# A change to a kernel

A Trainium2 kernel in raw Bass. Each change is traced through the code before it is run; then its result is given, and at the end why.

## The inputs

From the reference program:

~~~python
kernel_name = 'mk_flamingo_gated_d1_seqx_r4_0e168e'
~~~

The reference program's inputs, by name, type and shape:

~~~text
x: float32 [4, 1024, 256]
ctx_1024: float32 [4, 77, 256]
mask_BxS2_if1: int32 [4, 77]
g_xattn: float32 [1]
g_ffn: float32 [1]
L0_xattn_Wq: float32 [256, 256]
L0_xattn_Wk: float32 [256, 256]
L0_xattn_Wv: float32 [256, 256]
L0_xattn_Wo: float32 [256, 256]
L0_ffn_Wr: float32 [48, 256]
L0_ffn_W1: float32 [48, 4, 256, 256]
L0_ffn_b1: float32 [48, 4, 256]
L0_ffn_W2: float32 [48, 4, 256, 64]
L0_ffn_b2: float32 [48, 4, 64]
~~~

## The kernel

This version passes the check below. Parts that the changes do not touch are left out, as marked.

~~~python
from contextlib import ExitStack
import concourse.bass as bass
from concourse import mybir
F32 = mybir.dt.float32
BF16 = mybir.dt.bfloat16
I32 = mybir.dt.int32
U32 = mybir.dt.uint32
ALU = mybir.AluOpType
ACT = mybir.ActivationFunctionType
AX = mybir.AxisListType
one = bass.ds
P = 128
B, N, D = 4, 1024, 256
NK = 77
H, DK = 16, 16
DV = DK + 1
E, S, M, KO = 48, 4, 256, 64
KC = D // P
TOK = B * N
NT = TOK // P
# ... lines 21 to 23 left out
FLAT = HH * NK
ROWS = 32
RG = P // ROWS
HR = ROWS // DK
WIDE = KC * HR * NK
PV_AT, LG_AT = WIDE, 512 - P
CH = 124
NCH = -(-FLAT // CH)
# ... lines 32 to 37 left out
NG = NT // LT
# ... lines 39 to 44 left out
W = 12
# ... lines 46 to 48 left out
XG = 8
# ... lines 50 to 53 left out
TLAG, SLAG, DLAG, OLAG, GLAG = 1, 2, 3, 4, 5
SETS = NT // 8
# ... lines 56 to 59 left out
EARLY_WARM, CTX_WARM, STEP_WARM = 10, 2, 6
JUMP = 6
ISSUES = 43
STATS_AT = {2: (1,), 3: (2, 3), 4: (4, 5), 5: (6,), 6: (7,)}
FIRST = 6
FOLD = 1 + 2 * SORT
# ... lines 66 to 83 stand in the diff
    n = min(CH, FLAT - a)
    return a, n, a // NK, (a + n - 1) // NK - a // NK + 1
def behind(e, piece):
    return ISSUES * ((S + 1) * (e - W) + piece) // ((S + 1) * (E - W)) + 1
def there(k, lag):
    return not isinstance(k, int) or 0 <= k - lag < NT
def past(t, back):
    return not isinstance(t, int) or t >= back
def apart(eng, s, value):
    value = value if isinstance(value, int) else eng.to_reg(value)
    eng.wait_ge(s["ready"], 1)
# ... lines 95 to 98 left out
def build(nc, x, ctx_in, mask, g_xattn, g_ffn, Wq, Wk, Wv, Wo, Wr, W1, b1, W2, b2, out):
    normed = nc.dram_tensor("normed", [TOK, D], F32, kind="Internal").ap()
    table = nc.dram_tensor("table", [E * NL * CAP, 2], F32, kind="Internal").ap()
    idtab = nc.dram_tensor("idtab", [E * NL * CAP, 1], U32, kind="Internal").ap()
    out_rows = out.rearrange("b n d -> (b n) d")
    with ExitStack() as ctx:
        def sb(name, shape, dt=F32):
# ... lines 106 to 113 stand in the diff
        s = {n: ctx.enter_context(nc.semaphore(n)) for n in names}
        x_in = [ctx.enter_context(nc.semaphore(f"x_in{i}")) for i in range(2 * B + 2)]
        x2_stored = [ctx.enter_context(nc.semaphore(f"x2_stored{i}")) for i in range(2)]
        w_in = [ctx.enter_context(nc.semaphore(f"w_in{i}")) for i in range(W)]
# ... lines 118 to 120 left out
        xall = sb("xall", [P, NT, D])
        proj = sb("proj", [P, 4 * KC * D + B * KC * NCH * 3 * DV])
        wq, wk, wv, wo = (proj[:, i * KC * D:(i + 1) * KC * D].rearrange("p (k n) -> p k n", k=KC) for i in range(4))
        keyroom = sb("keyroom", [P, 4928])
        kblk = keyroom[:, 0:B * KC * HR * NK].rearrange("p (a f) -> p a f", a=B * KC)
        vblk = proj[0:CH, 4 * KC * D:].rearrange("p (b q w) -> p b q w", b=B, q=KC * NCH)
        wrT = sb("wrT", [P, KC, E])
        b1T = sb("b1T", [P, E * S, 2])
        mask_col = sb("mask_col", [NK, B], I32)
        keep_col = sb("keep_col", [NK, B])
        causal = sb("causal", [P, NK], BF16)
        ident = sb("ident", [P, P])
# ... lines 133 to 136 left out
        gate_in = sb("gate_in", [P, 2])
        filler = sb("filler", [1, 4])
        gate = sb("gate", [P, 2])
        xn = sb("xn", [P, 2, D])
        xT = sb("xT", [P, 2, KC, P])
        qT = sb("qT", [P, 2, KC, P])
        prob = sb("prob", [P, 2, H * NK])
        probT = sb("probT", [P, 2, KC * NCH, P])
        early_t, early_p = probT[:].rearrange("p a q t -> p (a q t)"), prob[:].rearrange("p a f -> p (a f)")
        ctx_sb = early_t[0:NK, 0:B * D].rearrange("p (b d) -> p b d", b=B)
        ctxT = early_t[:, B * D:B * D + KC * B * NK].rearrange("p (c n) -> p c n", c=KC)
        lists = sb("lists", [LP, 2, NG, CAP])
# ... lines 149 to 158 stand in the diff
        top = sb("top", [P, 2, H])
        den = sb("den", [P, 2, H])
        o_sb = sb("o_sb", [P, 2, D])
        oT = sb("oT", [P, 2, KC, P])
        x2 = sb("x2", [P, 2, D])
        x2T = sb("x2T", [P, 2, KC, P])
        ln1 = [sb(f"ln1_{n}", [P, *w]) for n, w in (("st", (SETS, 6)), ("mv", (NT, 2)), ("var", (NT, 1)),
                                                    ("rstd", (NT, 2)))]
        mask_row, keep_row, scratch, kept_of = (
            t[0:NK].rearrange(how)[:, 0:B * NK].rearrange("p (b k) -> p b k", b=B)
# ... lines 169 to 174 stand in the diff
        ln2 = [sb(f"ln2_{n}", [P, 2, w]) for n, w in (("st", 6), ("mv", 2), ("var", 1), ("rstd", 2))]
        logit = sb("logit", [LP, GB * GT * P])
        work = sb("work", [LP, 3, GT * P])
# ... lines 178 to 182 left out
        w1 = [sb(f"w1_{i}", [P, S, KC, M])[:] for i in range(KEPT)]
        w2 = [sb(f"w2_{i}", [P, S, 2, KO])[:] for i in range(KEPT)]
        W1S, W2S = S * KC * M, S * 2 * KO
# ... lines 186 to 192 left out
        b2T = sb("b2T", [P, S // 2, E])
# ... lines 194 to 203 left out
        both = sb("both", [LP, E])
# ... lines 205 to 228 left out
        tab = prob[0:LP].rearrange("p a f -> p (a f)")[:, 0:NG * CAP * 2].rearrange("p (l c w) -> p l c w", l=NG, w=2)
        xpairs = xall[:].rearrange("p (n u) d -> p n u d", u=2)
        xt_ps, q_psum = bank[2][:, 0:D], bank[2][:, D:2 * D]
        ot_ps, y_psum = bank[3][:, 0:D], bank[3][:, D:2 * D]
# ... lines 233 to 238 stand in the diff
        block = ctx.enter_context(nc.Block())
        @block.sync
        def _(sp):
            def load_x(b, u, j=0, n=4):
                at = u * HALF + j * P
                sp.dma_start(xpairs[:, 4 * b + j:4 * b + j + n, u, :],
                             x[b, at:at + n * P, :].rearrange("(j p) d -> p j d", p=P)).then_inc(x_in[2 * b + u + (2 * B if n < 4 and not j else 0)], 16)
            def load_w1(e, *slices):
                for sl in slices or range(S):
# ... lines 248 to 254 left out
            def load_proj(dst, src, sem):
                sp.dma_start(dst, src.rearrange("(k p) n -> p k n", p=P)).then_inc(s[sem], 16)
            sp.dma_start(ctx_sb, ctx_in.rearrange("b k d -> k b d")).then_inc(s["ctx_in"], 16)
            load_proj(wv, Wv, "wv_in")
# ... lines 259 to 266 stand in the diff
                load_x(i // 2, i % 2)
            for e in range(KEPT):
                load_w1(e)
# ... lines 270 to 295 left out
            for e in range(W, E):
# ... lines 297 to 300 left out
                sp.wait_ge(s["issued"], behind(e, S))
# ... lines 302 to 305 left out
        def _(pool):
            made = [0]
            def make(ins):
                made[0] += 1
                ins.then_inc(s["consts"], 1)
                pool.wait_ge(s["consts"], made[0])
            def affine(t, compare, fill, base, pattern, channel):
                make(pool.affine_select(out=t, in_=t, compare_op=compare, fill=fill, base=base, pattern=pattern,
                                        channel_multiplier=channel))
            make(pool.memset(ident[:], 0.0))
            affine(ident[:], ALU.not_equal, 1.0, 0, [[-1, P]], 1)
            make(pool.memset(shifted, 0.0))
# ... lines 318 to 323 stand in the diff
            make(pool.memset(minus_half[:], -0.5))
            make(pool.memset(logit[:], 0.0))
            for i, (n, by) in enumerate((("filed", 4), ("taken", 1), ("ready", 1))):
                pool.memset(filler[:, i:i + 1], 0.0).then_inc(s[n], by)
            make(pool.tensor_copy(ident16[:], ident[:]))
            make(pool.memset(zeros, 0.0))
# ... lines 330 to 335 stand in the diff
            for t in (both, lim, wz, counts, cuts, run):
                make(pool.memset(t[:], 0.0))
            make(pool.memset(unit[:], 1.0))
            make(pool.tensor_copy(both[0:E], ident[0:E, 0:E]))
            make(pool.tensor_copy(both[G2:LP], ident[0:E, 0:E]))
            make(pool.tensor_copy(both16[:], both[:]))
            assert made[0] == C_READY
            def rstd(n, i, w, ln, ready, last, mid, done):
                _, mv, var, to = ln
                pool.wait_ge(s[ready], last)
                pool.tensor_scalar(var[:, i:i + w, :], mv[:, i:i + w, 1:2], EPS, None, ALU.add).then_inc(s[mid], 1)
# ... lines 347 to 355 stand in the diff
                                 ).then_inc(s["filed"], 1)
                pool.tensor_scalar(ids_by_step[:, q:q + 1, :], i8[:, v:v + 1].rearrange("p a r w -> p a (r w)"),
                                   listbase[:, q // LT:q // LT + 1], None, ALU.add).then_inc(s["filed"], 1)
            def first_rstd(g):
                rstd(g, SETS * g, SETS, ln1, "aggr1", SETS * g + SETS, "var1", "rstd1")
            def subtract_top(t):
                v = t % 2
                pool.wait_ge(s["top_done"], t + 1)
                p = prob[:, v, :].rearrange("p (h k) -> p h k", h=H)
                pool.tensor_tensor(p, top[:, v, :].rearrange("p (h a) -> p h a", a=1).broadcast_to([P, H, NK]), p,
                                   ALU.subtract).then_inc(s["p_sub"], 1)
            def step(k):
                if there(k, GLAG):
                    t = k - GLAG
                    rstd(2 * t, t % 2, 1, ln2, "aggr2", t + 1, "var2", "var2")
                    pool.wait_ge(s["var2"], 2 * t + 2)
                    pool.tensor_scalar(ln2[3][:, t % 2, 1:2], ln2[1][:, t % 2, 0:1], ln2[3][:, t % 2, 0:1], -1.0, ALU.mult,
# ... lines 373 to 383 stand in the diff
                    file(k - PICK - 1, (k - PICK - 1) % 2)
            first_rstd(0)
            for k in range(NT + GLAG):
# ... lines 387 to 389 left out
            assert q + 1 == STEPS - LT
            make(pool.iota(slot_i.bitcast(I32), pattern=[[1, CAP]], base=0, channel_multiplier=0))
            make(pool.iota(base_i.bitcast(I32), pattern=[[1, CAP]], base=0, channel_multiplier=NL * CAP))
            make(pool.memset(base_f, 0.0))
            make(pool.tensor_copy(slot_f, slot_i.bitcast(I32)))
            make(pool.tensor_copy(base_f[0:E], base_i[0:E].bitcast(I32)))
# ... lines 396 to 400 left out
            pool.wait_ge(s["pt_ps"], len(GROUPS) * NT)
# ... lines 402 to 423 left out
            def scatter(e):
# ... lines 425 to 427 left out
                pool.indirect_dma_start(out_rows, bass.IndirectOffsetOnAxis(ap=meta[:, e, 0:1].bitcast(U32), axis=0),
                                        yo[:, e % 2, :], None, compute_op=ALU.add).then_inc(s["scattered"], 16)
# ... lines 430 to 459 left out
        def _(dve):
            prep = [0]
            def link(ins, more=False):
                prep[0] += 1
                ins.then_inc(s["v_prep"], 1)
                if not more:
                    dve.wait_ge(s["v_prep"], prep[0])
            def statistics(g):
                for i in range(2):
                    dve.wait_ge(x_in[g // 2 * 2 + i + (0 if g else 2 * B)], 16)
                for i in range(SETS):
                    if g:
                        dve.wait_ge(s["aggr1"], SETS * (g - 1) + i + 1)
                    dve.bn_stats(ln1[0][:, i, :], xall[:, SETS * g + i, :]).then_inc(s["stat1"], 1)
                for i in range(SETS):
                    dve.wait_ge(s["stat1"], SETS * g + i + 1)
                    dve.bn_aggr(ln1[1][:, SETS * g + i, :], ln1[0][:, i, :]).then_inc(s["aggr1"], 1)
            link(dve.memset(bank[1][:], 0.0))
            dve.wait_ge(s["p_prep"], 1)
            for c in range(KC):
                link(dve.tensor_copy(ctxT[:, c, :], score_ps[:, c, 0:B * NK]), True)
            assert prep[0] == V_CTX
            dve.wait_ge(s["mask_in"], 32)
            link(dve.tensor_scalar(keep_col[:], mask_col[:], 0.0, None, ALU.not_equal), True)
            link(dve.tensor_scalar(keep_row, mask_row, 0.0, None, ALU.not_equal))
            dve.wait_ge(s["consts"], C_EARLIER)
# ... lines 486 to 527 stand in the diff
                    i = CHUNKS[at]
                    _, rows, _, nh = chunk(i)
                    link(dve.tensor_copy(vblk[0:rows].rearrange("p b (c i) w -> p c b i w", c=KC)
                                         [:, :, :, i, 0:nh * DV], block_ps(at)), True)
# ... lines 532 to 556 left out
            def tops(t):
                v = t % 2
                dve.wait_ge(s["s_out"], t + 1)
                if t >= 2:
                    dve.wait_ge(s["p_sub"], t - 1)
                dve.tensor_reduce(top[:, v, :], prob[:, v, :].rearrange("p (h k) -> p h k", h=H), AX.X, ALU.min
                                  ).then_inc(s["top_done"], 1)
            def weighted(t):
                v = t % 2
                pv = pv_psum.rearrange("p c (h d) -> p c h d", d=DV)
                inverse = den[:, v, :].rearrange("p (c h a) -> p c h a", c=KC, a=1)
                dve.wait_ge(s["pv_ps"], KC * t + KC)
                dve.reciprocal(inverse, pv[:, :, :, DK:DV]).then_inc(s["den_done"], 1)
                dve.wait_ge(s["den_done"], t + 1)
                if t >= 2:
                    dve.wait_ge(s["oT_ps"], t - 1)
                dve.tensor_tensor(o_sb[:, v, :].rearrange("p (c h d) -> p c h d", c=KC, d=DK), pv[:, :, :, 0:DK],
                                  inverse.broadcast_to([P, KC, HH, DK]), ALU.mult).then_inc(s["o_ready"], 1)
            def first_sum(t):
                dve.wait_ge(s["y_ps"], t + 1)
                dve.scalar_tensor_tensor(out=xall[:, t:t + 1, :], in0=y_psum.rearrange("p (a d) -> p a d", a=1),
                                         scalar=gate[:, 0:1], in1=xall[:, t:t + 1, :], op0=ALU.mult,
                                         op1=ALU.add).then_inc(s["x1_ready"], 1)
            def second_stats(t):
                dve.wait_ge(s["x1_ready"], t + 1)
                dve.bn_stats(ln2[0][:, t % 2, :], xall[:, t:t + 1, :]).then_inc(s["stat2"], 1)
# ... lines 583 to 586 left out
            def fold(n=1):
                for i in range(folded[0], min(folded[0] + n, FOLDS)):
                    folded[0] += 1
                    if i < CHAIN:
# ... lines 591 to 596 left out
                        if stage == 0:
                            ins = dve.tensor_tensor(b, a if l > 1 else lval[:, 0, :], lval[:, l, ::-1], ALU.max)
                        else:
                            ins = compare(dve, a, b, 1, CAP >> stage, part)
                    elif i < CHAIN + FOLD + 1:
# ... lines 602 to 607 left out
                        elif part == 0:
                            dve.wait_ge(s["filed"], 2 * LT * 5 + 4)
                            ins = dve.tensor_tensor(b[:, 0:CAP], folds[SORT % 2], lval[:, 4, ::-1], ALU.max)
                        else:
                            dve.wait_ge(s["filed"], 2 * LT * 7 + 4)
                            ins = dve.tensor_tensor(b[:, CAP:2 * CAP], lval[:, 5, :], lval[:, 6, ::-1], ALU.max)
                    else:
# ... lines 615 to 618 left out
                        if stage == 0:
                            both_of = pairs[SORT % 2]
                            ins = dve.tensor_tensor(b, both_of[:, 0:CAP], both_of[:, CAP:2 * CAP][:, ::-1], ALU.max)
                        else:
                            ins = compare(dve, a, b, 1, CAP >> stage, part)
                    ins.then_inc(s["premerge"], 1)
            def step(k):
                q, at = k - PICK, (k - PICK) % LT
                picking, folding = k >= PICK, folded[0] < CHAIN and k > PICK + 2 * LT
# ... lines 628 to 639 stand in the diff
                        statistics(g)
                if picking:
                    take_out(q, at, 0)
# ... lines 643 to 668 left out
            def last_step(k):
# ... lines 670 to 687 left out
                if there(k, OLAG) and not there(k, DLAG):
                    second_stats(k - OLAG)
                take_out(q, at, 2)
                places_of(q, at, 2)
                if there(k, OLAG) and not there(k, DLAG):
                    second_aggr(k - OLAG)
                most_of(q, at, 3)
                if there(k, DLAG):
                    weighted(k - DLAG)
                take_out(q, at, 3)
# ... lines 698 to 704 stand in the diff
                        statistics(g)
            for k in range(NT + SLAG, NT + GLAG):
                last_step(k)
# ... lines 708 to 714 left out
            assert folded[0] == FOLDS
# ... lines 716 to 723 left out
            dve.wait_ge(s["consts"], C_MERGE)
# ... lines 725 to 770 left out
            dve.wait_ge(s["turn"], 1)
            dve.tensor_copy(slot_of[:], bank[0][:, 0:E]).then_inc(s["slots_ready"], 1)
# ... lines 773 to 776 left out
            def biased(e):
# ... lines 778 to 780 left out
                for c in range(S // 2):
                    dve.tensor_scalar(yT[:, e % 2, c, :], bank[3 - 2 * (e % 2)][:, c * P:(c + 1) * P],
                                      b2T[:, c, e:e + 1], None, ALU.add).then_inc(s["yT_sb"], 1)
# ... lines 784 to 801 left out
        def _(act):
            for dst, src, sem in (
                    (mask_row, mask.rearrange("(a b) k -> a b k", a=1).broadcast_to([NK, B, NK]), "mask_in"),
                    (mask_col[:].rearrange("p (b a) -> p b a", a=1), mask.rearrange("b (k a) -> k b a", a=1), "mask_in"),
                    (gate_in[:, 0:1], g_xattn.rearrange("(a b) -> a b", a=1).broadcast_to([P, 1]), "small_in"),
                    (gate_in[:, 1:2], g_ffn.rearrange("(a b) -> a b", a=1).broadcast_to([P, 1]), "small_in"),
                    (wr_sb, Wr, "small_in"),
                    (b1_sb, b1.rearrange("e s m -> (e s) m").rearrange("(a p) m -> p a m", a=2), "small_in"),
# ... lines 810 to 823 stand in the diff
                    act.activation(dst[:, v, :, :], src.rearrange("p (c t) -> p c t", c=KC), ACT.Copy, scale=scale
                                   ).then_inc(s[done], 1)
                def probs_out(g):
                    t, v = k - DLAG, (u + DLAG) % 2
                    q0, q1 = GROUPS[g]
                    act.wait_ge(s["pt_ps"], 3 * t + g + 1)
                    act.activation(probT[0:CH, v, q0:q1, :], bank[g % 2][0:CH, 0:P * (q1 - q0)]
                                   .rearrange("p (q t) -> p q t", t=P), ACT.Copy).then_inc(s["pt_sb"], 1)
                if there(k, SLAG):
                    t, v = k - SLAG, (u + SLAG) % 2
# ... lines 834 to 843 stand in the diff
                    probs_out(0)
                    probs_out(1)
                if there(k, GLAG):
# ... lines 847 to 851 left out
                    act.activation(x2[:, v, :], xall[:, t, :], ACT.Identity, bias=ln2[3][:, v, 1:2],
                                   scale=ln2[3][:, v, 0:1]).then_inc(s["x2_ready"], 1)
                if k < NT + SLAG and there(k, OLAG):
                    turn_out(k - OLAG, (u + OLAG) % 2, "oT_ps", ot_ps, oT, "oT_sb")
# ... lines 856 to 870 left out
                if there(k, SLAG):
                    t, v = k - SLAG, (u + SLAG) % 2
                    act.wait_ge(s["p_sub"], t + 1)
                    act.activation(prob[:, v, :], prob[:, v, :], ACT.Exp).then_inc(s["p_exp"], 1)
# ... lines 875 to 881 left out
            act.activation(tab[:, :, :, 1], vexp, ACT.Copy, scale=wz[:, 0:1]).then_inc(s["exp_done"], 1)
# ... lines 883 to 899 left out
        def _(pe):
            def warm(n, to=bank[3][:, 0:P]):
                for _ in range(n):
                    pe.matmul(to, ident[:], ident[:], start=True, stop=True)
            pe.wait_ge(s["consts"], C_IDENT)
            warm(EARLY_WARM)
            pe.wait_ge(s["ctx_in"], 16)
            pe.wait_ge(s["consts"], C_SHIFTED)
            for c in range(KC):
                for b in range(B):
                    mm = pe.transpose(score_ps[:, c, b * NK:(b + 1) * NK], ctx_sb[:, b, c * P:(c + 1) * P],
                                      ident[0:NK, 0:NK])
            mm.then_inc(s["p_prep"], 1)
# ... lines 913 to 930 stand in the diff
                for k in range(KC):
                    mm = pe.matmul(score_ps[:, 2 + c, 0:B * NK], wk[:, k, c * P:(c + 1) * P], kept_ctxT[:, k, :],
                                   start=(k == 0), stop=(k == KC - 1))
            mm.then_inc(s["p_prep"], 1)
            vheads = vaug.rearrange("p b (c h) d -> p c b h d", c=KC)
            def value_blocks(a, b):
                for at in range(a, b):
                    start, n, h0, nh = chunk(CHUNKS[at])
                    for h in range(nh):
                        first = CH - (NK * (h0 + h) - start)
                        mm = pe.matmul(block_ps(at)[:, :, :, h * DV:(h + 1) * DV], shifted[:, first:first + n],
                                       vheads[:, :, :, h0 + h, :], start=True, stop=True)
                mm.then_inc(s["p_prep"], 1)
            def turn_params():
                pe.wait_ge(s["small_in"], 80)
                for c in range(KC):
                    pe.transpose(bank[0][:, c * E:(c + 1) * E], wr_sb[:, c * P:(c + 1) * P], ident[0:E, 0:E])
                    pe.transpose(bank[0][:, (KC + c) * E:(KC + c + 1) * E], b2_sb[:, c * P:(c + 1) * P], ident[0:E, 0:E])
                for c in range(2):
                    for a in range(2):
                        mm = pe.transpose(bank[1][:, (2 * c + a) * 2 * E:(2 * c + a + 1) * 2 * E], b1_sb[:, a, c::2],
                                          ident[0:2 * E, 0:2 * E])
                mm.then_inc(s["p_prep"], 1)
            def turn(dst, src, v, done):
                for c in range(KC):
                    mm = pe.transpose(dst[:, c * P:(c + 1) * P], src[:, v, c * P:(c + 1) * P], ident[:])
                mm.then_inc(s[done], 1)
            def turn_probs(k, u, g):
                t, v = k - DLAG, (u + DLAG) % 2
                if g == 0:
                    pe.wait_ge(s["p_exp"], t + 1)
                    if past(t, 1):
                        pe.wait_ge(s["pt_sb"], 3 * t)
                elif g == 2:
                    pe.wait_ge(s["pt_sb"], 3 * t + 1)
                q0, q1 = GROUPS[g]
                for q in range(q0, q1):
                    a, n, _, _ = chunk(q % NCH)
                    a += FLAT * (q // NCH)
                    mm = pe.transpose(bank[g % 2][0:n, (q - q0) * P:(q - q0 + 1) * P], prob[:, v, a:a + n], ident[:])
                mm.then_inc(s["pt_ps"], 1)
# ... lines 972 to 976 left out
            def project(t):
                pe.wait_ge(s["oT_sb"], t + 1)
                for i in range(KC):
                    mm = pe.matmul(y_psum, oT[:, t % 2, i, :], wo[:, i, :], start=(i == 0), stop=(i == KC - 1))
                mm.then_inc(s["y_ps"], 1)
# ... lines 982 to 984 left out
            def logits(k, t):
# ... lines 986 to 989 left out
                if there(k, SLAG):
                    pe.wait_ge(s["s_out"], k - SLAG + 1)
                for i in range(KC):
                    mm = pe.matmul(lg_psum[G2 * v:G2 * v + E, :], wrT[:, i, :], x2T[:, v, i, :],
                                   start=(i == 0), stop=(i == KC - 1))
                mm.then_inc(s["lg_ps"], 1)
            def values(k, c):
                t, v = k - DLAG, (k - DLAG) % 2
                if c == 0:
                    pe.wait_ge(s["pt_sb"], 3 * t + 2)
                    if there(k, SLAG):
                        pe.wait_ge(s["s_out"], k - SLAG + 1)
                    if past(t, 1):
                        pe.wait_ge(s["o_ready"], t)
                for q in range(NCH):
                    _, n, h0, nh = chunk(q)
                    if c * NCH + q == GROUPS[2][0]:
                        pe.wait_ge(s["pt_sb"], 3 * t + 3)
                    mm = pe.matmul(pv_psum[:, c, h0 * DV:(h0 + nh) * DV], probT[0:n, v, c * NCH + q, :],
                                   vblk[0:n, t // 8, c * NCH + q, 0:nh * DV], start=(q == 0), stop=(q == NCH - 1),
                                   skip_group_check=True)
                mm.then_inc(s["pv_ps"], 1)
            def step(k, u):
                if there(k, SLAG):
                    t, v = k - SLAG, (u + SLAG) % 2
                    pe.wait_ge(s["q_sb"], t + 1)
                    if t >= 1:
                        pe.wait_ge(s["s_out"], t)
# ... lines 1018 to 1022 left out
                    for c in range(KC):
                        for g in range(RG):
                            mm = pe.matmul(score_out[:, g, c, :], qT[ROWS * g:ROWS * (g + 1), v, c, :],
                                           kblk[ROWS * g:ROWS * (g + 1), t // 8 * KC + c, :], start=(c == 0),
                                           stop=(not masked and c == KC - 1), skip_group_check=True)
                    if masked:
                        for g in range(RG):
                            mm = pe.matmul(score_ps[:, g, 0:WIDE], ident16[:], causal[:].rearrange(
# ... lines 1031 to 1045 stand in the diff
                    pe.wait_ge(s["v_prep"], V_BLOCKS)
                if k < NT + SLAG:
                    if there(k, DLAG):
                        turn_probs(k, u, 0)
                        turn_probs(k, u, 1)
# ... lines 1051 to 1063 stand in the diff
                    if there(k, GLAG):
                        turn_normed(k - GLAG)
                    if there(k, DLAG):
                        values(k, 1)
                    if there(k, GLAG):
                        logits(k, k - GLAG)
                    if there(k, OLAG):
                        project(k - OLAG)
                else:
                    if there(k, OLAG):
                        turn_sums(k - OLAG)
# ... lines 1075 to 1077 left out
                    if there(k, OLAG):
                        project(k - OLAG)
                    if there(k, DLAG):
                        turn_probs(k, u, 2)
                    turn_normed(k - GLAG)
                    if there(k, DLAG):
# ... lines 1084 to 1095 stand in the diff
                if k == DLAG + 1:
                    warm(STEP_WARM)
                step(k, k % 8)
            pe.wait_ge(s["consts"], C_MERGE)
            pe.matmul(bank[0][:, 0:E], base_f, both[:], start=True, stop=False)
            for g in range(NG):
                pe.wait_ge(s["merge"], MERGE_CUTS + g + 1)
                mm = pe.matmul(bank[0][:, 0:E], steps16[:, g, :], both16[:], start=False, stop=(g + 1 == NG))
            mm.then_inc(s["turn"], 1)
            warm(WARM)
            def turn_tokens(e):
# ... lines 1107 to 1109 left out
                for c in range(KC):
                    mm = pe.transpose(bank[2][:, D * (e % 2) + c * P:D * (e % 2) + (c + 1) * P], xg[e % XG][:, c::2],
                                      ident[:])
                mm.then_inc(s["xg_ps"], 1)
            def hidden(e, half):
# ... lines 1115 to 1119 left out
                for m in range(NM // 2 * half, NM // 2 * (half + 1)):
                    sl, c = divmod(m, 2)
                    for k in range(KC):
                        mm = pe.matmul(h_psum[e % 2][:, m, :], w1[e % W][:, sl, k, c::2], xgT[:, e % 2, k, :],
                                       start=(k == 0), stop=(k == KC - 1))
                mm.then_inc(s["h_ps"], 1)
            def output(e):
# ... lines 1127 to 1129 left out
                for pair in range(S // 2):
                    for c in range(2):
                        for half in range(2):
                            sl = 2 * pair + half
                            mm = pe.matmul(bank[3 - 2 * (e % 2)][KO * half:KO * (half + 1), pair * P:(pair + 1) * P],
                                           w2[e % W][:, sl, c, :], hT[:, e % 2, 2 * sl + c, :],
                                           start=(c == 0), stop=(c == 1))
                mm.then_inc(s["y2_ps"], 1)
            def turn_back(e):
# ... lines 1139 to 1141 left out
                for c in range(S // 2):
                    mm = pe.transpose(bank[0][:, c * P:(c + 1) * P], yT[:, e % 2, c, :], ident[:])
                mm.then_inc(s["back_ps"], 1)
# ... lines 1145 to 1174 left out
~~~

## The check

Each version is built for the chip and then run in the instruction-level simulator with its race detector on. The run must end, and the outputs must be finite and agree with the reference within bounds. A version can fail by a data race, a semaphore race, a deadlock, NaN or inf, wrong values, a read of memory that it has not written, or a refusal by the build. The simulator fills memory that was never written with NaN and refuses most reads of bytes that still belong to an earlier tile.

## Change 1, to the kernel above

~~~diff
--- before.py
+++ after.py
@@ -66,18 +66,21 @@
 CHAIN = 3 * FOLD
 FOLDS = CHAIN + 2 * FOLD + 1
 V_CTX = 1 + KC
-V_KEPT = V_CTX + 9
+V_KEPT = V_CTX + 7
 V_KEPT_CTX = V_KEPT + KC
-V_VALUES = V_KEPT_CTX + 1 + B
-V_KEYS = V_VALUES + 1 + HR
-V_PARAMS = V_KEYS + 3
-V_FIRST = V_PARAMS + 3
+V_CENTRED = V_KEPT_CTX + 1
+V_KEYS = V_CENTRED + 1 + HR
+V_VALUES = V_KEYS + 3
+V_FIRST = V_VALUES + 3
 V_BLOCKS = V_FIRST + NCH - 3
-C_IDENT, C_SHIFTED, C_EARLIER, C_HEADS, C_ALL = 2, 4, 6, 9, 14
-C_READY = C_ALL + 13
+C_IDENT, C_SHIFTED, C_EARLIER, C_MEAN, C_HEADS, C_ALL = 2, 4, 6, 7, 10, 15
+C_MASKS = C_ALL + 2
+C_READY = C_MASKS + 13
 C_MERGE = C_READY + 5
-A_GATE = 1
-A_KEYS = A_GATE + HR
+A_KEYS = HR
+A_GATE = A_KEYS + 1
+A_PARAMS = A_GATE + 3
+A_VALUES = A_PARAMS + 2
 MERGE_LIM, MERGE_SUM, MERGE_CUTS = 21, 36, 42
 def chunk(i):
     a = CH * i
@@ -106,8 +109,8 @@
             return ctx.enter_context(nc.sbuf_tensor(name, shape, dt))
         score_ps = ctx.enter_context(nc.psum_tensor("score_ps", [P, 4, 512], F32))
         bank = [ctx.enter_context(nc.psum_tensor(f"bank{i}", [P, 512], F32)) for i in range(4)]
-        names = """ready ctx_in wk_in wv_in wts_in mask_in small_in consts v_prep a_prep p_prep
-            stat1 aggr1 var1 rstd1 xn_ready xT_ps xT_sb q_ps q_sb s_ps top_done p_exp pt_ps pt_sb pv_ps den_done
+        names = """ready ctx_in wk_in wv_in wq_in wo_in mask_in small_in consts v_prep a_prep p_prep
+            stat1 aggr1 var1 rstd1 xT_ps xT_sb q_ps q_sb s_ps top_done p_exp pt_ps pt_sb pv_ps den_done
             o_ready s_out p_sub oT_ps oT_sb y_ps x1_ready stat2 aggr2 var2 rstd2 x2_ready x2T_ps x2T_sb lg_ps lg_sb
             issued eight places taken filed out_stored premerge tab_ids ids_stored merge exp_done turn table_stored slots_ready
             xg_ps xg_sb h_ps h_act y2_ps yT_sb back_ps yo_ready scattered""".split()
@@ -149,10 +152,10 @@
         lval, ids = lists[:, 0], lists[:, 1].bitcast(U32)
         early_l = lists[0:NK].rearrange("p a g c -> p (a g c)")
         vaug = early_l[:, 0:B * H * DV].rearrange("p (b h d) -> p b h d", b=B, h=H)
-        b1_sb = early_p[0:2 * E, B * H * DV:B * H * DV + 2 * M].rearrange("p (a m) -> p a m", a=2)
-        wr_sb = early_p[0:E, B * H * DV + 2 * M:B * H * DV + 2 * M + D]
+        b1_sb = early_p[0:2 * E, H * NK:H * NK + 2 * M].rearrange("p (a m) -> p a m", a=2)
+        wr_sb = early_p[0:E, H * NK + 2 * M:H * NK + 2 * M + D]
         shifted = early_l[:, B * H * DV:B * H * DV + 2 * CH + NK]
-        b2_at = B * H * DV + 2 * M + D + 2 * CH + NK
+        b2_at = H * NK + 2 * M + D
         b2_sb = early_p[0:E, b2_at:b2_at + D]
         after = B * D + KC * B * NK
         kept_ctxT = early_t[:, after:after + KC * B * NK].rearrange("p (c n) -> p c n", c=KC)
@@ -169,6 +172,8 @@
             for t, how in ((o_sb, "p a d -> p (a d)"), (x2, "p a d -> p (a d)"), (x2T, "p a c t -> p (a c t)"),
                            (oT, "p a c t -> p (a c t)")))
         mask_row = mask_row.bitcast(I32)
+        inverse = xT[0:NK].rearrange("p a c t -> p (a c t)")[:, 0:B * NK].rearrange("p (b k) -> p b k", b=B)
+        mean_of = qT[:, 0, 0, :]
         earlier = x2[0:NK].rearrange("p a d -> p (a d)")[:, B * NK:(B + 1) * NK]
         zeros = xn[:, 1, 0:NK]
         count, first_kept = (xn[0:NK, 0, i * B:(i + 1) * B] for i in range(2))
@@ -233,6 +238,8 @@
         pv_psum, lg_psum = score_ps[:, 0:KC, PV_AT:PV_AT + HH * DV], score_ps[:, KC, LG_AT:]
         score_out = score_ps[:, :, 0:WIDE].rearrange("p g (c x) -> p g c x", c=KC)
         h_psum = [score_ps[:, 2 * v:2 * v + 2, :].rearrange("p a (m t) -> p (a m) t", t=P) for v in range(2)]
+        mean_ps = bank[3][:, 0:D]
+        value_ps = [bank[b][0:NK, 0:D] for b in range(2)] + [bank[3][0:NK, 0:D], bank[3][0:NK, D:2 * D]]
         def block_ps(at):
             _, n, _, nh = chunk(CHUNKS[at])
             return bank[(0, 1, 3, 0, 1)[at]][0:n, 0:KC * B * DV * nh].rearrange("p (c b w) -> p c b w", c=KC, b=B)
@@ -259,8 +266,8 @@
             load_proj(wk, Wk, "wk_in")
             load_x(0, 0, 0, 2)
             load_x(0, 1, 0, 2)
-            load_proj(wq, Wq, "wts_in")
-            load_proj(wo, Wo, "wts_in")
+            load_proj(wq, Wq, "wq_in")
+            load_proj(wo, Wo, "wo_in")
             load_x(0, 0, 2, 2)
             load_x(0, 1, 2, 2)
             for i in range(2, 2 * B):
@@ -318,6 +325,7 @@
             affine(shifted, ALU.not_equal, 1.0, CH, [[-1, 2 * CH + NK]], 1)
             make(pool.memset(earlier, 1.0))
             affine(earlier, ALU.is_gt, 0.0, 0, [[-1, NK]], 1)
+            make(pool.memset(mean_of, 1.0 / D))
             make(pool.memset(head_of[:], 1.0))
             affine(head_of[:], ALU.is_ge, 0.0, 0, [[-DK, HH]], 1)
             affine(head_of[:], ALU.is_ge, 0.0, DK - 1, [[DK, HH]], -1)
@@ -330,6 +338,12 @@
             make(pool.affine_select(out=causal[:], in_=zeros, compare_op=ALU.is_ge, fill=MASKED, base=0,
                                     pattern=[[-1, NK]], channel_multiplier=1))
             assert made[0] == C_ALL
+            pool.wait_ge(s["mask_in"], 32)
+            make(pool.tensor_scalar(inverse, mask_row, 0.0, None, ALU.is_equal))
+            pool.wait_ge(s["v_prep"], V_CTX + 1)
+            make(pool.tensor_tensor(kept_of, ident[0:NK, 0:NK].rearrange("p (b k) -> p b k", b=1).broadcast_to([NK, B, NK]),
+                                    keep_col[:].rearrange("p (b k) -> p b k", k=1).broadcast_to([NK, B, NK]), ALU.mult))
+            assert made[0] == C_MASKS
             make(pool.iota(listbase_i[:], pattern=[[N, B], [GT * P, GB]], base=0, channel_multiplier=0))
             make(pool.iota(listbase_i[G2:LP], pattern=[[N, B], [GT * P, GB]], base=HALF, channel_multiplier=0))
             make(pool.tensor_copy(listbase[:], listbase_i[:]))
@@ -347,9 +361,6 @@
                 pool.wait_ge(s[mid], n + 1)
                 pool.tensor_tensor(to[:, i:i + w, 0:1], var[:, i:i + w, :], minus_half[:, 0:w].rearrange(
                     "p (w a) -> p w a", a=1), ALU.pow).then_inc(s[done], 1)
-            def normalise(t, u, ln, i, to, done):
-                pool.tensor_scalar(to[:, u, :], xall[:, t, :], ln[1][:, i, 0:1], ln[3][:, i, 0:1], ALU.subtract,
-                                   ALU.mult).then_inc(s[done], 1)
             def file(q, v):
                 pool.wait_ge(s["places"], RS * q + RS)
                 pool.tensor_copy(lval_by_step[:, q:q + 1, :], m8[:, v:v + 1].rearrange("p a r w -> p a (r w)")
@@ -373,11 +384,6 @@
                                        ALU.mult).then_inc(s["rstd2"], 1)
                 if there(k, SLAG):
                     subtract_top(k - SLAG)
-                if there(k, 0):
-                    if k >= 2:
-                        pool.wait_ge(s["xT_ps"], k - 1)
-                    pool.wait_ge(s["rstd1"], k // SETS + 1)
-                    normalise(k, k % 2, ln1, k, xn, "xn_ready")
                 for g in STATS_AT.get(k, ()):
                     first_rstd(g)
                 if past(k, PICK + 1):
@@ -486,42 +492,36 @@
             def wide(t, how, **sizes):
                 return t.rearrange(how, **sizes).broadcast_to([NK, B, NK])
             link(dve.tensor_tensor(scratch, keep_row, wide(earlier, "p (b k) -> p b k", b=1), ALU.mult))
-            link(dve.tensor_scalar(keep_row, keep_row, -1.0, 1.0, ALU.mult, ALU.add), True)
             link(dve.tensor_reduce(count, scratch, AX.X, ALU.add))
             link(dve.scalar_tensor_tensor(out=first_kept, in0=count, scalar=0.0, in1=keep_col[:], op0=ALU.is_equal,
                                           op1=ALU.mult))
-            link(dve.tensor_tensor(scratch, keep_row, wide(first_kept, "p (b k) -> p b k", k=1), ALU.mult), True)
-            link(dve.tensor_tensor(kept_of, wide(ident[0:NK, 0:NK], "p (b k) -> p b k", b=1),
-                                   wide(keep_col[:], "p (b k) -> p b k", k=1), ALU.mult))
+            dve.wait_ge(s["consts"], C_MASKS)
+            link(dve.tensor_tensor(scratch, inverse, wide(first_kept, "p (b k) -> p b k", k=1), ALU.mult))
             link(dve.tensor_tensor(kept_of, kept_of, scratch, ALU.add), True)
             assert prep[0] == V_KEPT
-            statistics(0)
             dve.wait_ge(s["p_prep"], 3)
             for c in range(KC):
                 link(dve.tensor_copy(kept_ctxT[:, c, :], score_ps[:, c, 0:B * NK]), True)
             assert prep[0] == V_KEPT_CTX
-            link(dve.tensor_copy(vaug[:, :, :, DK:DV], keep_col[:].rearrange("p (b h a) -> p b h a", h=1, a=1)
-                                 .broadcast_to([NK, B, H, 1])), True)
-            for b in range(B):
-                link(dve.tensor_scalar(vaug[:, b, :, 0:DK], bank[b][0:NK, 0:D].rearrange("p (h d) -> p h d", h=H),
-                                       keep_col[:, b:b + 1], None, ALU.mult), True)
-            assert prep[0] == V_VALUES
+            statistics(0)
             dve.wait_ge(s["p_prep"], 4)
+            link(dve.tensor_tensor(wq, wq, mean_ps.rearrange("p (k n) -> p k n", k=1).broadcast_to([P, KC, D]),
+                                   ALU.subtract), True)
+            assert prep[0] == V_CENTRED
             dve.wait_ge(s["consts"], C_HEADS)
             keys = kblk.rearrange("p (b c) (h k) -> p b c h k", c=KC, h=HR)
             link(dve.tensor_reduce(odd_even[:], head_of[:].rearrange("p (g h) -> p h g", h=HR), AX.X, ALU.add))
+            dve.wait_ge(s["p_prep"], 5)
             for h in range(HR):
                 link(dve.tensor_scalar(keys[:, :, 0, h, :], score_ps[:, 2, 0:B * NK].rearrange("p (b k) -> p b k", b=B),
                                        odd_even[:, h:h + 1], None, ALU.mult), True)
             assert prep[0] == V_KEYS
-            def prepare_rest():
-                dve.wait_ge(s["p_prep"], 5)
-                link(dve.tensor_copy(wrT[:], bank[0][:, 0:KC * E].rearrange("p (c e) -> p c e", c=KC)))
-                link(dve.tensor_copy(b2T[:], bank[0][:, KC * E:2 * KC * E].rearrange("p (c e) -> p c e", c=KC)))
-                link(dve.tensor_copy(b1T[:].rearrange("p n c -> p c n"),
-                                     bank[1][:, 0:2 * E * S].rearrange("p (c n) -> p c n", c=2)))
-                assert prep[0] == V_PARAMS
-                dve.wait_ge(s["a_prep"], A_GATE)
+            link(dve.tensor_copy(vaug[:, :, :, DK:DV], keep_col[:].rearrange("p (b h a) -> p b h a", h=1, a=1)
+                                 .broadcast_to([NK, B, H, 1])), True)
+            for b in range(2):
+                link(dve.tensor_scalar(vaug[:, b, :, 0:DK], value_ps[b].rearrange("p (h d) -> p h d", h=H),
+                                       keep_col[:, b:b + 1], None, ALU.mult), True)
+            assert prep[0] == V_VALUES
             def place_blocks(a, b, turned):
                 dve.wait_ge(s["p_prep"], turned)
                 for at in range(a, b):
@@ -628,12 +628,12 @@
                 if picking:
                     most_of(q, at, 0)
                 if k == DLAG:
-                    place_blocks(3, NCH, 7)
+                    place_blocks(3, NCH, 9)
                     assert prep[0] == V_BLOCKS
                 if there(k, SLAG):
                     tops(k - SLAG)
                 if k == SLAG:
-                    place_blocks(0, 3, 6)
+                    place_blocks(0, 3, 8)
                     assert prep[0] == V_FIRST
                 if k >= SLAG:
                     for g in STATS_AT.get(k, ()):
@@ -698,7 +698,7 @@
                 places_of(q, at, 3)
             for k in range(NT + SLAG):
                 if k == SLAG:
-                    prepare_rest()
+                    dve.wait_ge(s["a_prep"], A_GATE)
                 step(k)
                 if k < SLAG:
                     for g in STATS_AT.get(k, ()):
@@ -810,14 +810,29 @@
                     (b2_sb, b2.rearrange("e s k -> e (s k)"), "small_in")):
                 act.dma_start(dst, src, allow_slow_non_contiguous=True).then_inc(s[sem], 16)
             act.preload_act_table(ACT.Exp)
-            act.wait_ge(s["small_in"], 80)
-            act.activation(gate[:], gate_in[:], ACT.Tanh).then_inc(s["a_prep"], 1)
-            act.wait_ge(s["p_prep"], 4)
-            act.wait_ge(s["v_prep"], V_VALUES + 1)
+            act.wait_ge(s["xT_ps"], 1)
+            act.activation(xT[:, 0, :, :], xt_ps.rearrange("p (c t) -> p c t", c=KC), ACT.Copy).then_inc(s["xT_sb"], 1)
+            act.wait_ge(s["p_prep"], 5)
+            act.wait_ge(s["v_prep"], V_CENTRED + 1)
             keys = kblk.rearrange("p (b c) (h k) -> p b c h k", c=KC, h=HR)
             for h in range(HR):
                 act.activation(keys[:, :, 1, h, :], score_ps[:, 3, 0:B * NK].rearrange("p (b k) -> p b k", b=B),
                                ACT.Copy, scale=odd_even[:, h:h + 1]).then_inc(s["a_prep"], 1)
+            act.wait_ge(s["small_in"], 80)
+            act.activation(gate[:], gate_in[:], ACT.Tanh).then_inc(s["a_prep"], 1)
+            def place_params():
+                act.wait_ge(s["p_prep"], 6)
+                for to, src in ((wrT[:], bank[0][:, 0:KC * E].rearrange("p (c e) -> p c e", c=KC)),
+                                (b2T[:], bank[0][:, KC * E:2 * KC * E].rearrange("p (c e) -> p c e", c=KC)),
+                                (b1T[:].rearrange("p n c -> p c n"),
+                                 bank[1][:, 0:2 * E * S].rearrange("p (c n) -> p c n", c=2))):
+                    act.activation(to, src, ACT.Copy).then_inc(s["a_prep"], 1)
+            def place_values():
+                act.wait_ge(s["p_prep"], 7)
+                act.wait_ge(s["v_prep"], V_CTX + 1)
+                for b in range(2, B):
+                    act.activation(vaug[:, b, :, 0:DK], value_ps[b].rearrange("p (h d) -> p h d", h=H), ACT.Copy,
+                                   scale=keep_col[:, b:b + 1]).then_inc(s["a_prep"], 1)
             def step(k, u):
                 def turn_out(t, v, ready, src, dst, done, scale=1.0):
                     act.wait_ge(s[ready], t + 1)
@@ -834,10 +849,14 @@
                     act.wait_ge(s["s_ps"], t + 1)
                     if t >= 2:
                         act.wait_ge(s["pt_ps"], 3 * (t - 1))
-                    act.activation(prob[:, v, :].rearrange("p (c g x) -> p g c x", c=KC, g=RG), score_out, ACT.Copy
-                                   ).then_inc(s["s_out"], 1)
-                if there(k, TLAG):
+                    act.wait_ge(s["rstd1"], t // SETS + 1)
+                    act.activation(prob[:, v, :].rearrange("p (c g x) -> p g c x", c=KC, g=RG), score_out, ACT.Copy,
+                                   scale=ln1[3][:, t, 0:1]).then_inc(s["s_out"], 1)
+                if there(k, TLAG) and k > TLAG:
                     turn_out(k - TLAG, (u + TLAG) % 2, "xT_ps", xt_ps, xT, "xT_sb")
+                if k == SLAG:
+                    place_params()
+                    place_values()
                 if k >= NT + SLAG and there(k, OLAG):
                     turn_out(k - OLAG, (u + OLAG) % 2, "oT_ps", ot_ps, oT, "oT_sb")
                 if there(k, DLAG):
@@ -913,18 +932,40 @@
             warm(CTX_WARM)
             pe.wait_ge(s["v_prep"], V_CTX)
             pe.wait_ge(s["wv_in"], 16)
-            for b in range(B):
-                for k in range(KC):
-                    mm = pe.matmul(bank[b][0:NK, 0:D], ctxT[:, k, b * NK:(b + 1) * NK], wv[:, k, :],
-                                   start=(k == 0), stop=(k == KC - 1))
-            mm.then_inc(s["p_prep"], 1)
+            def values_of(a, b):
+                for i in range(a, b):
+                    for k in range(KC):
+                        mm = pe.matmul(value_ps[i], ctxT[:, k, i * NK:(i + 1) * NK], wv[:, k, :],
+                                       start=(k == 0), stop=(k == KC - 1))
+                mm.then_inc(s["p_prep"], 1)
+            def turn_x(t):
+                if t % SETS == 0:
+                    for i in range(2):
+                        pe.wait_ge(x_in[t // SETS // 2 * 2 + i + (0 if t else 2 * B)], 16)
+                for c in range(KC):
+                    mm = pe.transpose(xt_ps[:, c * P:(c + 1) * P], xall[:, t, c * P:(c + 1) * P], ident[:])
+                mm.then_inc(s["xT_ps"], 1)
+            def query(t):
+                v = t % 2
+                pe.wait_ge(s["xT_sb"], t + 1)
+                for c in range(KC):
+                    for i in range(KC):
+                        mm = pe.matmul(q_psum[:, c * P:(c + 1) * P], wq[:, i, c * P:(c + 1) * P], xT[:, v, i, :],
+                                       start=(i == 0), stop=(i == KC - 1))
+                mm.then_inc(s["q_ps"], 1)
+            values_of(0, 2)
             pe.wait_ge(s["v_prep"], V_KEPT)
             for c in range(KC):
                 for b in range(B):
                     mm = pe.matmul(score_ps[:, c, b * NK:(b + 1) * NK], ctx_sb[:, b, c * P:(c + 1) * P],
                                    kept_of[:, b, :], start=True, stop=True)
             mm.then_inc(s["p_prep"], 1)
-            warm(CTX_WARM, score_ps[:, 3, 0:P])
+            turn_x(0)
+            pe.wait_ge(s["consts"], C_MEAN)
+            pe.wait_ge(s["wq_in"], 16)
+            for k in range(KC):
+                mm = pe.matmul(mean_ps, mean_of, wq[:, k, :], start=(k == 0), stop=(k == KC - 1))
+            mm.then_inc(s["p_prep"], 1)
             pe.wait_ge(s["v_prep"], V_KEPT_CTX)
             pe.wait_ge(s["wk_in"], 16)
             for c in range(KC):
@@ -1031,15 +1072,14 @@
                                 "p (h k) -> p h k", h=1).broadcast_to([P, KC * HR, NK]), start=False, stop=True,
                                 skip_group_check=True)
                     mm.then_inc(s["s_ps"], 1)
-                if k == SLAG:
-                    pe.wait_ge(s["v_prep"], V_PARAMS)
-                    value_blocks(0, 3)
-                if there(k, TLAG):
-                    t, v = k - TLAG, (u + TLAG) % 2
-                    pe.wait_ge(s["xn_ready"], t + 1)
+                if there(k, TLAG) and k > TLAG:
                     if there(k, GLAG + 1):
                         pe.wait_ge(s["x2T_sb"], k - GLAG)
-                    turn(xt_ps, xn, v, "xT_ps")
+                    turn_x(k - TLAG)
+                if k == SLAG:
+                    pe.wait_ge(s["v_prep"], V_VALUES)
+                    turn_params()
+                    values_of(2, B)
                 if k == DLAG:
                     pe.wait_ge(s["v_prep"], V_FIRST)
                     value_blocks(3, NCH)
@@ -1051,13 +1091,10 @@
                     if there(k, OLAG):
                         turn_sums(k - OLAG)
                     if there(k, TLAG):
-                        t, v = k - TLAG, (u + TLAG) % 2
-                        pe.wait_ge(s["xT_sb"], t + 1)
-                        for c in range(KC):
-                            for i in range(KC):
-                                mm = pe.matmul(q_psum[:, c * P:(c + 1) * P], wq[:, i, c * P:(c + 1) * P], xT[:, v, i, :],
-                                               start=(i == 0), stop=(i == KC - 1))
-                        mm.then_inc(s["q_ps"], 1)
+                        query(k - TLAG)
+                    if k == SLAG:
+                        pe.wait_ge(s["a_prep"], A_VALUES)
+                        value_blocks(0, 3)
                     if there(k, DLAG):
                         turn_probs(k, u, 2)
                         values(k, 0)
@@ -1084,12 +1121,12 @@
                         values(k, 0)
                         values(k, 1)
                     logits(k, k - GLAG)
-            pe.wait_ge(s["v_prep"], V_VALUES)
             for k in range(NT + GLAG):
                 if k == TLAG:
-                    pe.wait_ge(s["wts_in"], 32)
+                    pe.wait_ge(s["v_prep"], V_CENTRED)
+                if k == OLAG:
+                    pe.wait_ge(s["wo_in"], 16)
                 if k == SLAG:
-                    turn_params()
                     pe.wait_ge(s["v_prep"], V_KEYS)
                     pe.wait_ge(s["a_prep"], A_KEYS)
                     pe.wait_ge(s["consts"], C_ALL)
~~~

### Trace

1. Hunks in order.
 - Constants: the `V_*`, `C_*`, `A_*` counts are renumbered.
 - Names: `wts_in` is split into `wq_in`/`wo_in`; `xn_ready` goes.
 - `b1_sb`, `wr_sb`, `b2_sb` move to columns from `H * NK` in `early_p` (`prob`).
 - New views: `inverse` (xT), `mean_of` (qT), `mean_ps` (bank 3), `value_ps` (banks 0, 1 and both halves of 3).
 - Sync: two separate weight semaphores.
 - Pool: `mean_of` memset, `inverse`, `kept_of`; `normalise` removed.
 - Vector: the mask chain is shortened, `statistics(0)` moves, `wq` is centred, two values are placed, `prepare_rest` goes.
 - Scalar: early xT copy, keys, gate, `place_params`, `place_values`, rstd as the score scale.
 - Tensor: `values_of`, `turn_x`, `query`, mean matmul, and a new order at k == 2.

2. Algebra. `mean_ps` = (1/256) summed over 2×128 rows of `wq`, in every partition, because `mean_of` is a constant [128,128]. Then x·(wq − mean) = (x − mean(x))·wq. The missing factor rstd is applied per row by `scale=ln1[3][:, t, 0:1]`; tokens are on partitions there, so a [128,1] scale fits. The causal term is also multiplied, by a positive number, so order survives. Its exact size is in `MASKED`, whose definition is left out; near-unit rstd keeps it large.

3. Pool counts. ident 2, shifted 4, earlier 6, mean 7, head_of 10; minus_half 11, logit 12, ident16 13, zeros 14, causal 15. The filler memsets do not use `make`. That gives C_MEAN 7, C_HEADS 10, C_ALL 15, and two masks give 17. The remaining 13 up to C_READY are as before. Counts agree.

4. Vector counts. KC=2, so V_CTX=3 (one memset, two copies). Then keep_col, keep_row, scratch, count, first_kept, scratch, kept_of: 7, V_KEPT=10. Two copies give 12, centring 13. odd_even plus HR=2 keys give 16. The ones column and b=0,1 give V_VALUES=19, three blocks V_FIRST=22.

5. `p_prep` counts on Tensor: context 1, `values_of(0, 2)` 2, kept context 3, mean 4, keys 5, params 6, `values_of(2, B)` 7, blocks 8 and 9. Readers of the last seven wait 3, 4, 5, 6, 7, 8, 9 respectively. `a_prep`: keys 2, gate 3, params 6, values 8 = A_VALUES. Each is raised by one engine only.

6. Does Pool's new wait form a cycle with Vector? Pool waits `V_CTX + 1`, which keep_col's increment gives. Vector issues keep_col before its own `dve.wait_ge(s["consts"], C_MASKS)`. V_CTX needs p_prep 1, which needs only `C_SHIFTED`=4 from Pool, and the `ctx_in` load. The wait graph runs one way.

7. `inverse` lies on xT columns 0..307, covering xT[:,0] and part of xT[:,1]. Can the early Scalar write to xT[:,0] overrun Vector's read? Vector's read is among the seven links. Tensor waits `V_KEPT` before `turn_x(0)`, and Scalar waits `xT_ps` ≥ 1. The read finishes first. Pool's write precedes it through C_MASKS.

8. `mean_of` is qT[:,0,0,:]. Its reader waits C_MEAN; the first overwriter is the q copy of t=0, behind `q_ps`, which Tensor raises after the mean matmul. Matmuls complete in program order by the Trainium skill's tensor-engine page. `kept_of` in oT is read before p_prep 3, well ahead of the first oT write at k=4.

9. `wq` in place: Tensor waits `wq_in` 16, reads, raises p_prep 4; Vector then writes. `query(0)` at k=1 follows `pe.wait_ge(s["v_prep"], V_CENTRED)`. The subtraction has one PSUM input (`mean_ps`) and SBUF for the rest, which meets the PSUM page's limit. `wo` is first used by `project` at k=4, where `wo_in` is awaited.

10. Parameters: b1 takes columns 1232..1743, wr 1744..1999, b2 2000..2255, below 2464. All lie in prob[:,1]. prob[:,0] is written at k=2 without touching them; prob[:,1] is first written by Scalar at k=3, after `place_params` waited p_prep 6, hence after the transposes read them. Scalar waits `small_in` 80 earlier.

11. x loads for `turn_x`: t=0 waits x_in[8], x_in[9], the first two column pairs, covering tiles 0..3. t=4 waits x_in[0], [1]; t=8 waits [2], [3]; t=28 waits [6], [7]. These match `statistics`. `first_sum(t)` overwrites xall[:,t] only behind `y_ps`, later on Tensor than `turn_x(t)`.

12. Bank 2. `turn_x(1)` at k=2 follows `query(0)`, which waited `xT_sb` 1, and follows the wait for `q_sb` 1, so neither the Scalar read of xt_ps nor that of q_psum overlaps it. `query(1)` waits `xT_sb` 2. A middle trip, t=12, repeats this with `q_sb` t. The `x2T_sb` wait for turn_normed is kept. The last turn is t=31 at k=32. xT slot t%2 is rewritten only after `xT_ps` t+1, issued after `query(t-2)`.

13. Banks 0, 1, 3 at k=2. Values 0 and 1 sit in banks 0 and 1 until V_VALUES; Tensor waits that before `turn_params`. Bank 3's mean was read by V_CENTRED, and the removed warm-up leaves no stray write to bank 3 there. Values 2 and 3 are successive complete groups in bank 3; the second `start` clears bits, not data. `value_blocks(0, 3)`, writing banks 0, 1, 3, follows `A_VALUES`=8, so Scalar has finished reading all three. Question: are `vaug` halves from both engines complete? V_VALUES and A_VALUES close both.

14. Order at k=2. Scalar: scores, xT of t=1, params, values, later q and exp. Tensor: scores, turn_x(1), params, values, query(1), blocks. Vector: `tops(0)` before `place_blocks(0, 3, 8)`; Pool: subtract. Could the exp of t=0 hold A_VALUES? It follows `place_values` on Scalar. Vector's `A_GATE`=3 wait is served before Scalar's loop.

15. rstd. Removing `normalise` drops Pool's `rstd1` and `xT_ps` waits; the score copy now carries `rstd1` ≥ t//4+1. t=0 needs 1: `first_rstd(0)` runs before Pool's loop. t=4 at k=6 needs 2, raised by Pool at k=2 after `subtract_top(0)`, itself needing only t=0. t=28 at k=30 needs 8, raised at k=6. No circular need.

16. Readers of the Scalar-written wrT, b2T: Tensor waited A_VALUES; Vector waited p_prep 8, which Tensor raises after that. b1T's reader is in left-out lines, as are other possible uses of removed names; nothing printed uses one.

17. Weighing. No count, view or wait was found broken. The riskiest new access is xT[:,0] being written early over `inverse`, closed by `pe.wait_ge(s["v_prep"], V_KEPT)` ahead of `turn_x(0)`. Next is reuse of banks 0, 1, 3 at k=2, closed by `pe.wait_ge(s["a_prep"], A_VALUES)`. The forecast is that the version passes.

Verdict before the run: it passes the check (chance of passing: 84 in 100).

### Result

The version passed the check. It also gave the right result on a Trainium2 chip.

## Why change 1 passed

A near version failed with a data race:

~~~text
PsumBankConflict: PSUM bank conflict (core 0): Activation READ(bank2) and the earlier PE WRITE(bank2) both use PSUM bank 6, partitions 0-31, and nothing orders them: the earlier instruction is PE instruction #36 and engine Activation is only synchronized with PE instructions through #34.
Prior Instruction I-6423 :  PE Matmult out=[dt.float32@bank2_set+256:[[512, 128], [1, 256]]] in=[dt.float32@proj_set+256:[[4088, 128], [1, 256]], dt.float32@qT_set:[[512, 128], [1, 128]]] start_tensor_calc=False stop_tensor_calc=True tile_size=(128, 128) tile_position=(0, 0)  update:S[p_prep]++1
[cut]
~~~

From that version to this one:

~~~diff
--- before.py
+++ after.py
@@ -153,8 +153,8 @@
         early_l = lists[0:NK].rearrange("p a g c -> p (a g c)")
         vaug = early_l[:, 0:B * H * DV].rearrange("p (b h d) -> p b h d", b=B, h=H)
-        b1_sb = early_p[0:2 * E, B * H * DV:B * H * DV + 2 * M].rearrange("p (a m) -> p a m", a=2)
-        wr_sb = early_p[0:E, B * H * DV + 2 * M:B * H * DV + 2 * M + D]
+        b1_sb = early_p[0:2 * E, H * NK:H * NK + 2 * M].rearrange("p (a m) -> p a m", a=2)
+        wr_sb = early_p[0:E, H * NK + 2 * M:H * NK + 2 * M + D]
         shifted = early_l[:, B * H * DV:B * H * DV + 2 * CH + NK]
-        b2_at = B * H * DV + 2 * M + D + 2 * CH + NK
+        b2_at = H * NK + 2 * M + D
         b2_sb = early_p[0:E, b2_at:b2_at + D]
         after = B * D + KC * B * NK
@@ -239,4 +239,5 @@
         score_out = score_ps[:, :, 0:WIDE].rearrange("p g (c x) -> p g c x", c=KC)
         h_psum = [score_ps[:, 2 * v:2 * v + 2, :].rearrange("p a (m t) -> p (a m) t", t=P) for v in range(2)]
+        mean_ps = bank[3][:, 0:D]
         value_ps = [bank[b][0:NK, 0:D] for b in range(2)] + [bank[3][0:NK, 0:D], bank[3][0:NK, D:2 * D]]
         def block_ps(at):
@@ -505,5 +506,5 @@
             statistics(0)
             dve.wait_ge(s["p_prep"], 4)
-            link(dve.tensor_tensor(wq, wq, q_psum.rearrange("p (k n) -> p k n", k=1).broadcast_to([P, KC, D]),
+            link(dve.tensor_tensor(wq, wq, mean_ps.rearrange("p (k n) -> p k n", k=1).broadcast_to([P, KC, D]),
                                    ALU.subtract), True)
             assert prep[0] == V_CENTRED
@@ -964,5 +965,5 @@
             pe.wait_ge(s["wq_in"], 16)
             for k in range(KC):
-                mm = pe.matmul(q_psum, mean_of, wq[:, k, :], start=(k == 0), stop=(k == KC - 1))
+                mm = pe.matmul(mean_ps, mean_of, wq[:, k, :], start=(k == 0), stop=(k == KC - 1))
             mm.then_inc(s["p_prep"], 1)
             pe.wait_ge(s["v_prep"], V_KEPT_CTX)
~~~

The place most easily broken is bank 2 at tile 0. `turn_x(0)` transposes into `xt_ps`, columns 0 to D of `bank[2]`, and raises `xT_ps`. Scalar's only wait before `act.activation(xT[:, 0, :, :], xt_ps...` is `act.wait_ge(s["xT_ps"], 1)`. Tensor then waits only for C_MEAN and `wq_in`, neither of which Scalar raises, before the two mean matmuls, so they can run during that read.

The line that removes the reported conflict is `mean_ps = bank[3][:, 0:D]`, which puts them in another bank. The diff also moves `b1_sb`, `wr_sb` and `b2_sb`. In the near version `b1_sb` began at column 1088, inside prob[:,0], which Scalar writes at k == 2 with nothing ordering that write behind `turn_params`. That is a separate hazard, which the message does not name and step 10 covers. The next write to bank 2, `query(0)`, waits `xT_sb` 1. In bank 3, Vector reads the mean before raising V_CENTRED, and Tensor waits for that at k == TLAG, before `values_of(2, B)` reuses the bank.

The near version wrote `pe.matmul(q_psum, mean_of, ...)`, the upper half of bank 2. The message names that write: `bank2_set+256`, inputs `proj_set+256` and `qT_set`, `p_prep` raised, PE #36, with Activation synchronized only through #34. The reading instruction is cut off, but the printed waits leave only the early `xt_ps` copy: every later Scalar activation stands behind `act.wait_ge(s["p_prep"], 5)`, which Tensor raises after that matmul.

The deciding rule comes from the message and from the Trainium skill's PSUM page: two engines on one bank and quadrant collide even at disjoint columns. By that page the near version risks PSUM_COLLISION and wrong data on the chip; not run.

The trace in hindsight. The forecast was right. Step 13 comes nearest, closing bank 3's reuse with V_CENTRED and A_VALUES. No step asks whether the mean matmul shares a bank with Scalar's tile-0 read: step 12 starts bank 2 at `turn_x(1)`, and step 17 names xT and the k=2 banks as the riskiest.

One slip, in step 13: "the removed warm-up leaves no stray write to bank 3 there". The removed call wrote `score_ps[:, 3, 0:P]`, not `bank[3]`; the earlier `warm(CTX_WARM)`, which does write `bank[3]`, stays.

Step 2 guessed the effect of `MASKED`; steps 8 and 12 leaned on the left-out q copy, and step 16 on left-out readers. The pass settles these for the tested inputs.

To carry over. When a matmul is added between a PSUM write that signals a reader on another engine and the next wait on that reader, check that its output lies in a different bank or quadrant, or that the reader waits for it before it reads, since with nothing to order them disjoint columns of one bank and quadrant still collide.
